# A change to a kernel

A Trainium2 kernel in raw Bass. Each change is traced through the code before it is run; then its result is given, and at the end why.

## The inputs

The reference program's inputs, by name, type and shape:

~~~text
x: float32 [6250, 256]
src: int32 [100000]
dst: int32 [100000]
edge_attr_12: float32 [100000, 12]
edge_attr_16: float32 [100000, 16]
edge_type_7: int32 [100000]
edge_type_8: int32 [100000]
edge_weight: float32 [100000]
L0_gnn_Ws1: float32 [256, 256]
L0_gnn_Wd1: float32 [256, 256]
L0_gnn_as1: float32 [8, 32]
L0_gnn_ad1: float32 [8, 32]
L0_gnn_We1: float32 [16, 256]
L0_gnn_ae1: float32 [8, 32]
L0_gnn_te1: float32 [7, 256]
L0_gnn_Wo1: float32 [256, 256]
L0_gnn_bo1: float32 [256]
L0_gnn_b1: float32 [256]
L0_gnn_lg1: float32 [256]
L0_gnn_lb1: float32 [256]
L0_gnn_Ws2: float32 [256, 256]
L0_gnn_Wd2: float32 [256, 256]
L0_gnn_as2: float32 [8, 32]
L0_gnn_ad2: float32 [8, 32]
L0_gnn_We2: float32 [16, 256]
L0_gnn_ae2: float32 [8, 32]
L0_gnn_te2: float32 [7, 256]
L0_gnn_Wo2: float32 [256, 256]
L0_gnn_bo2: float32 [256]
L0_gnn_b2: float32 [256]
L0_gnn_lg2: float32 [256]
L0_gnn_lb2: float32 [256]
L0_gnn_bng1: float32 [256]
L0_gnn_bnb1: float32 [256]
L0_gnn_bng2: float32 [256]
L0_gnn_bnb2: float32 [256]
L1_gnn_W_node_to_message: float32 [64, 256]
L1_gnn_W_radial_to_message: float32 [64, 12]
L1_gnn_W_lin1: float32 [64, 64]
L1_gnn_W_lin2: float32 [64, 64]
L1_gnn_b_lin2: float32 [64]
L1_gnn_W_message_to_node: float32 [256, 64]
L2_gnn_weight: float32 [8, 256, 256]
L2_gnn_sl_w: float32 [256, 256]
L2_gnn_sl_b: float32 [256]
L3_gnn_W: float32 [256, 256]
L3_gnn_a1: float32 [256, 1]
L3_gnn_a2: float32 [256, 1]
~~~

## The kernel

This version passes the check below. Parts that the changes do not touch are left out, as marked.

~~~python
from contextlib import ExitStack
import numpy as np
import concourse.bass as bass
from concourse import mybir
F32 = mybir.dt.float32
I32 = mybir.dt.int32
BF16 = mybir.dt.bfloat16
ALU = mybir.AluOpType
ACT = mybir.ActivationFunctionType
AX_X = mybir.AxisListType.X
P = 128
N_NODES = 6250
N_EDGES = 100000
D = 256
H = 8
C = D // H
# ... lines 17 to 21 left out
FILT = 64
# ... lines 23 to 27 left out
NT = -(-N_NODES // NPT)
# ... lines 29 to 36 left out
GROUP = 8
SETS = 4
BODY = GROUP * SETS
S = -(-(TE + NT - 1) // BODY) * BODY
NG = S // GROUP
# ... lines 42 to 49 left out
AGG = D + 2 * H + 1
# ... lines 51 to 78 left out
def buf_maker(nc, ctx, prefix):
    def sb(name, shape, dt=F32):
        return ctx.enter_context(nc.sbuf_tensor(f"{prefix}_{name}", shape, dt))
    def ps(name, shape):
        return ctx.enter_context(nc.psum_tensor(f"{prefix}_{name}", shape, F32))
# ... lines 84 to 88 left out
        sb, _ = buf_maker(nc, ctx, "const")
# ... lines 90 to 112 left out
def phase_index(nc, m, d, sem):
# ... lines 114 to 122 left out
    with ExitStack() as ctx:
        sb, ps = buf_maker(nc, ctx, "ix")
# ... lines 125 to 141 left out
        with nc.Block() as block:
# ... lines 143 to 153 left out
            def _(dve):
# ... lines 155 to 166 left out
                for v, pad in ((m.src_slot, 0), (m.rel_slot, 0), (m.w_slot, 0.0), (m.trow, 0), (m.nrow, NT - 1), (m.first, 0.0), (m.loc, -1.0), (m.loc_m, -1.0)):
# ... lines 168 to 170 left out
                for name, to in (("src", 1), ("dst", 0)):
                    ch.link(nc.vector.tensor_copy(x, flat(raw[name][:])))
                    floor_npt(flat(q[:]), x, t0, t1, wide_i[:])
                    ch.link(nc.vector.scalar_tensor_tensor(out=flat(rows[:, to, :, :]), in0=x, scalar=1.0, in1=flat(q[:]), op0=ALU.add, op1=ALU.add))
# ... lines 175 to 197 left out
                ch.do(nc.vector.tensor_copy(m.src_slot[:, 0:S], slot[:, 1, :]))
# ... lines 199 to 255 left out
def phase_edge_weights(nc, m, d, w, sem):
# ... lines 257 to 261 left out
    with ExitStack() as ctx:
        sb, ps = buf_maker(nc, ctx, "ew")
# ... lines 264 to 268 left out
        with nc.Block() as block:
            @block.sync
            def _(sp):
                sp.wait_ge(zeroed, 1)
                for l in range(2):
                    sp.dma_start(wt[0:EDIM, l, :], w[f"We{l + 1}"]).then_inc(loaded, 16)
                    sp.dma_start(wt[32:39, l, :], w[f"te{l + 1}"]).then_inc(loaded, 16)
                    sp.dma_start(ae[:, l, :], w[f"ae{l + 1}"].rearrange("h (o c) -> o (h c)", o=1).to_broadcast([39, D])).then_inc(loaded, 16)
            @block.vector
            def _(dve):
# ... lines 279 to 284 left out
                ch.do(nc.vector.tensor_reduce(m.fold[:, 0:2 * H], wt[:].rearrange("p l (h c) -> p (l h) c", c=C), AX_X, ALU.add))
# ... lines 286 to 296 left out
def phase_edge_terms(nc, m, d, sem):
# ... lines 298 to 306 left out
    copied = sem("terms_copied")
# ... lines 308 to 310 left out
    with ExitStack() as ctx:
        sb, ps = buf_maker(nc, ctx, "et")
# ... lines 313 to 315 left out
        turn = [sb(f"turn{h}", [P, HALF * Q]) for h in range(2)]
        psum = [ps(f"ps{h}", [P, HALF * Q]) for h in range(2)]
        with nc.Block() as block:
            @block.sync
            def _(sp):
                sp.wait_ge(zeroed, 2)
                with sp.Fori(0, NCH // 2) as it:
                    for b in range(2):
# ... lines 324 to 326 left out
                        sp.dma_start(ty[b][32:39, :], d.type7[0:1, bass.ds(n * (CH * P), CH * P)].to_broadcast([N_TYPES, CH * P])).then_inc(in_ready[b], 16)
                sp.wait_ge(copied, NCH * 2 + 2)
# ... lines 329 to 332 left out
            def _(dve):
# ... lines 334 to 340 left out
                def transposes(n):
                    for h in range(2):
                        dve.wait_ge(mm_ready, n * 2 + h + 5)
                        dve.wait_ge(copied, n * 2 + h + 1)
# ... lines 345 to 369 left out
            def _(act):
                act.sem_inc(copied, 2)
                act.sem_inc(turned, 2)
                with act.Fori(0, NCH // 2) as it:
                    for b in range(2):
                        for h in range(2):
                            n = it * 2 + b
                            act.wait_ge(turned, n * 2 + h + 3)
                            for l in range(2):
                                ins = nc.scalar.copy(terms[l][:, bass.ds(n * (CH * H) + h * (HALF * H), HALF * H)].rearrange("p (t h) -> p t h", h=H),
                                                     turn[h][:].rearrange("p (t k) -> p t k", k=Q)[:, :, l * H:(l + 1) * H])
                            ins.then_inc(copied, 1)
def phase_table_weights(nc, m, w, l, sem):
    loaded = sem("weights_loaded")
    step = sem("tw_step")
    with ExitStack() as ctx:
        sb, ps = buf_maker(nc, ctx, f"tw{l}")
# ... lines 387 to 389 left out
        with nc.Block() as block:
            @block.sync
            def _(sp):
                sp.dma_start(m.w_table[:, :, 0:D], w[f"Ws{l}"].rearrange("(k p) n -> p k n", p=P)).then_inc(loaded, 16)
                sp.dma_start(wd[:], w[f"Wd{l}"].rearrange("(k p) n -> p k n", p=P)).then_inc(loaded, 16)
                sp.dma_start(av[:, 0, :], w[f"ad{l}"].rearrange("h (o c) -> o (h c)", o=1).to_broadcast([P, D])).then_inc(loaded, 16)
                sp.dma_start(av[:, 1, :], w[f"as{l}"].rearrange("h (o c) -> o (h c)", o=1).to_broadcast([P, D])).then_inc(loaded, 16)
            @block.vector
            def _(dve):
# ... lines 399 to 404 left out
                for k in range(2):
                    ch.do(nc.vector.tensor_reduce(m.w_table[:, k, D:D + 2 * H], prod[:, k, :, :].rearrange("p a (h c) -> p (a h) c", c=C), AX_X, ALU.add))
# ... lines 407 to 420 left out
def phase_attention(nc, m, d, l, sem):
    x_ready = [sem(f"rows_gathered{b}") for b in range(SETS)]
    idx_ready = sem("index_ready")
    idx_pass = sem("index_pass")
# ... lines 425 to 436 left out
    shift_ready = sem("shifted")
    cols_ready = sem("max_columns")
    ex_ready = sem("exps")
    rhs_ready = sem("messages")
    o_ready = sem("slot_sums")
    copied = sem("sums_copied")
    acc_done = sem("added")
    row_stored = [sem(f"carry_stored{b}") for b in range(2)]
    zeroed = sem("agg_zeroed")
    acc_zeroed = sem("tables_zeroed")
    BANKS = 4
    with ExitStack() as ctx:
        sb, ps = buf_maker(nc, ctx, f"at{l}")
        x = [sb(f"x{b}", [P, GROUP, XW]) for b in range(SETS)]
        idx = [sb(f"idx{b}", [P, GROUP], I32) for b in range(SETS)]
        place = [sb(f"place{b}", [P, GROUP * P], BF16) for b in range(2)]
        terms = sb("terms", [P, TX * H])
# ... lines 454 to 460 stand in the diff
        shifted = sb("shifted", [P, GROUP, H])
        flag = sb("flag", [GROUP * H, P + 1])
        fwd = sb("fwd", [GROUP * H, P])
        mx = sb("mx", [GROUP * H, P])
# ... lines 465 to 490 stand in the diff
                def load_places(g, b):
                    sp.wait_ge(full_ready, g + 1)
                    sp.dma_start(place[b % 2][:], d.places[bass.ds(g * GROUP, GROUP), :].rearrange("(o s) p -> o (s p)", o=1).to_broadcast([P, GROUP * P])).then_inc(loc_ready[b % 2], 16)
                load_places(0, 0)
                load_places(1, 1)
                sp.dma_start(terms[:], d.terms[l - 1]).then_inc(terms_ready, 16)
                with sp.Fori(0, NG // 2 - 1) as it:
                    for b in range(2):
                        g = it * 2 + b
# ... lines 500 to 513 stand in the diff
            def _(pe):
                regs = [pe.alloc_register(f"pe_n{l}_{j}") for j in range(GROUP)]
                pe.sem_inc(ai_ready, 1)
                def dst_terms(g, b):
                    pe.load(regs, m.nrow[0:1, bass.ds(g * GROUP, GROUP)])
                    ns = [pe.snap(r, min_val=0, max_val=NT - 1) for r in regs]
                    pe.wait_ge(z_ready, g + 1)
                    pe.wait_ge(full_ready, g + 3)
                    for j in range(GROUP):
                        ins = nc.tensor.matmul(psA[:, j, :], fullT[:, j, :], m.a_ij[:, bass.ds(ns[j] * (2 * H) + H, H)], start=True, stop=True)
# ... lines 524 to 528 left out
                    nc.tensor.matmul(psX[:, 1, :], first[b % 2][:].rearrange("p j h -> p (j h)"), m.ident[:], start=True, stop=True).then_inc(xT_ready, 1)
                def turn_max(g, b):
                    pe.wait_ge(mT_ready, g + 2)
                    pe.wait_ge(cols_ready, g + 1)
                    nc.tensor.matmul(psM[:].rearrange("p j h -> p (j h)"), mx[:], m.ident[0:GROUP * H, 0:GROUP * H], start=True, stop=True).then_inc(m_ready, 1)
                def slot_sums(g, b, j):
# ... lines 535 to 540 stand in the diff
                turn_max(0, 0)
                dst_terms(1, 1)
                with pe.Fori(0, NTURN) as it:
                    for b in range(SETS):
                        g = it * SETS + b
# ... lines 546 to 558 left out
            def _(act):
                act.sem_inc(copied, BANKS)
                for b in range(2):
                    act.sem_inc(row_stored[b], 16)
                if l == 1:
                    for k in range(K_ACC):
                        act.dma_start(d.acc[k].rearrange("(c p) k -> p c k", p=P), m.zeros[:].unsqueeze(1).to_broadcast([P, NT + 1, D + 1])).then_inc(acc_zeroed, 16)
                regs = [act.alloc_register(f"act_n{l}_{j}") for j in range(GROUP)]
                act.wait_ge(terms_ready, 16)
                def tiles_of(g):
                    act.load(regs, m.nrow[0:1, bass.ds(g * GROUP, GROUP)])
                    ns = [act.snap(r, min_val=0, max_val=NT - 1) for r in regs]
                    return [nc.s_assert_within(g * GROUP + j - ns[j], 0, TX - 1, skip_runtime_bounds_check_because="node tiles are numbered so that this is an edge tile's number") for j in range(GROUP)]
                def pick_term(g, b, j, ts):
                    if j == 0:
                        act.wait_ge(pre_ready, g + 1)
                    ins = nc.scalar.copy(slot_terms[b % 2][:, j, :], terms[:, bass.ds(ts[j] * H, H)])
                    if j == GROUP - 1:
# ... lines 577 to 588 stand in the diff
                        pick_term(g, g, j, ts)
                exps(0, 0)
                with act.Fori(0, NTURN) as it:
                    for b in range(SETS):
                        g = it * SETS + b
                        act.wait_ge(row_stored[b % 2], it * 32 + (b // 2) * 16 + 16)
                        ts = tiles_of(g + 2)
# ... lines 596 to 605 left out
            def _(dve):
                regs = [dve.alloc_register(f"dve_n{l}_{j}") for j in range(GROUP)]
                nc.vector.memset(m.agg[:], 0.0).then_inc(zeroed, 1)
                nc.vector.memset(flag[:], 0.0).then_inc(zeroed, 1)
                dve.sem_inc(full_ready, 2)
                dve.sem_inc(z_ready, 1)
                dve.sem_inc(al_ready, 1)
# ... lines 613 to 619 stand in the diff
                    dve.load(regs, m.nrow[0:1, bass.ds(g * GROUP, GROUP)])
                    return [dve.snap(r, min_val=0, max_val=NT - 1) for r in regs]
                def onehotT(g, b, pair):
                    dve.wait_ge(loc_ready[b % 2], pair * 16 + 16)
                    dve.wait_ge(ai_ready, g + 1)
                    nc.vector.tensor_scalar(fullT[:].rearrange("p j e -> p (j e)"), place[b % 2][:], m.pidx[:, 0:1], None, ALU.is_equal).then_inc(full_ready, 1)
                def onehot(g, b):
                    at = bass.ds(g * GROUP, GROUP)
                    nc.vector.tensor_tensor(main[b % 2][:], m.iota[:, 0:P].unsqueeze(1).to_broadcast([P, GROUP, P]),
                                            m.loc_m[:, at].unsqueeze(2).to_broadcast([P, GROUP, P]), ALU.is_equal)
                def logits_1(g, b, turn):
                    nc.vector.tensor_copy(first[b % 2][:], m.first[:, bass.ds(g * GROUP, GROUP)].unsqueeze(2).to_broadcast([P, GROUP, H]))
                    dve.wait_ge(x_ready[b], turn * (16 * GROUP) + 16 * GROUP)
# ... lines 633 to 654 left out
                        nc.vector.tensor_tensor_scan(mx[:, ::-1], flag[:, P:0:-1], fwd[:, ::-1], -BIG, ALU.add, ALU.max).then_inc(mT_ready, 1)
                def shifts(g, b):
                    dve.wait_ge(m_ready, g + 1)
                    nc.vector.tensor_tensor(shifted[:], al[:], psM[:], ALU.subtract).then_inc(shift_ready, 1)
                    nc.vector.tensor_copy(x[b][:, :, D + 2 * H:AGG], first[b % 2][:, :, 0:1])
# ... lines 660 to 704 stand in the diff
                logits_1(0, 0, 0)
                logits_2(0, 0)
                logits_3(0, 0)
                onehotT(1, 1, 0)
                for step in range(3):
                    scans(0, 0, step)
                shifts(0, 0)
                for b in range(SETS):
                    period(b, b, 0, b > 0)
                with dve.Fori(1, NTURN) as it:
# ... lines 715 to 723 stand in the diff
    stored = sem("places_stored")
    with ExitStack() as ctx:
        sb, ps = buf_maker(nc, ctx, "pl")
        rows = sb("rows", [P, SCH, P], BF16)
        psum = [ps(f"ps{b}", [P, 4, P]) for b in range(2)]
        FULL = (S + 2 * GROUP) // P
        REST = (S + 2 * GROUP) % P
        with nc.Block() as block:
# ... lines 732 to 738 left out
            def _(dve):
# ... lines 740 to 742 left out
                nc.vector.tensor_copy(rows[0:REST, FULL, :], psum[1][0:REST, FULL - 4, :]).then_inc(copied, 1)
            @block.sync
            def _(sp):
                sp.wait_ge(copied, 1)
# ... lines 747 to 749 left out
def phase_carry(nc, m, d, l, cagg, sem):
# ... lines 751 to 757 left out
    ex_ready = sem("factors_ready")
    rows_ready = sem("rows_scaled")
    o_ready = sem("step_summed")
    acc_done = sem("step_added")
    W = SCH * P
    FULL = S // P
    BANKS = 4
    with ExitStack() as ctx:
        sb, ps = buf_maker(nc, ctx, f"cy{l}")
        rows = sb("rows", [P, SCH, AGG])
# ... lines 768 to 777 left out
        psO = [ps(f"psO{b}", [P, 512]) for b in range(BANKS)]
        with nc.Block() as block:
# ... lines 780 to 786 left out
            def _(pe):
# ... lines 788 to 798 left out
                for g in range(KS // GROUP):
                    pe.load(regs, m.step_chunk[0:1, g * GROUP:(g + 1) * GROUP])
                    cs = [pe.snap(r, min_val=0, max_val=SCH - 1) for r in regs]
                    for j in range(GROUP):
                        k = g * GROUP + j
                        if k >= BANKS:
                            pe.wait_ge(acc_done, k - BANKS + 1)
                        nc.tensor.matmul(psO[k % BANKS][:, 0:AGG], hot[:, k, :], rows[:].rearrange("p c k -> p (c k)")[:, bass.ds(cs[j] * AGG, AGG)], start=True, stop=True).then_inc(o_ready, 1)
            @block.scalar
            def _(act):
                act.wait_ge(diff_ready, 1)
                nc.scalar.activation(ex[:], diff[:], ACT.Exp).then_inc(ex_ready, 1)
            @block.vector
            def _(dve):
# ... lines 813 to 831 left out
                ch.do(nc.vector.tensor_tensor(hot[:], m.iota[:, 0:P].unsqueeze(1).to_broadcast([P, KS, P]), rel[:, 0, :].unsqueeze(2).to_broadcast([P, KS, P]), ALU.is_equal))
# ... lines 833 to 835 left out
                dve.wait_ge(ex_ready, 1)
                ch.wait()
                dve.wait_ge(diff_ready, 1)
                for c in range(SCH):
                    v = rows[:, c, 0:D].rearrange("p (h k) -> p h k", k=C)
                    ch.do(nc.vector.tensor_tensor(v, v, ex[:, c, :].unsqueeze(2).to_broadcast([P, H, C]), ALU.mult))
                ch.do(nc.vector.tensor_tensor(rows[:, :, D:D + H], rows[:, :, D:D + H], ex[:], ALU.mult))
                ch.do(nc.vector.tensor_tensor(rows[:, :, D + H:D + 2 * H], psB[0][:], f8[:], ALU.mult))
                nc.vector.tensor_copy(rows[:, :, D + 2 * H:AGG], f8[:, :, 0:1]).then_inc(rows_ready, 1)
                ch.wait()
                for g in range(KS // GROUP):
                    dve.load(regs, m.step_tile[0:1, g * GROUP:(g + 1) * GROUP])
                    ns = [dve.snap(r, min_val=0, max_val=NT - 1) for r in regs]
                    for j in range(GROUP):
                        k = g * GROUP + j
                        dve.wait_ge(o_ready, k + 1)
                        if k:
                            dve.wait_ge(acc_done, k)
                        to = cagg[:, bass.ds(ns[j] * AGG, AGG)]
                        nc.vector.tensor_tensor(to, to, psO[k % BANKS][:, 0:AGG], ALU.add).then_inc(acc_done, 1)
                dve.wait_ge(acc_done, KS)
def phase_factors(nc, m, d, l, cagg, fac, sem):
    step = sem("factor_step")
    diff_ready = sem("diff_ready")
    ex_ready = sem("exp_ready")
    with ExitStack() as ctx:
        sb, ps = buf_maker(nc, ctx, f"fa{l}")
# ... lines 863 to 866 left out
        agg = m.agg[:].rearrange("p (n k) -> p n k", k=AGG)
        cg = cagg[:].rearrange("p (n k) -> p n k", k=AGG)
        def bc(v):
            return v.to_broadcast([P, NT, H])
        with nc.Block() as block:
            @block.vector
            def _(dve):
# ... lines 874 to 877 left out
                ch.link(v.tensor_tensor(a[:], a[:], bc(m.self_term[:, (l - 1) * H:l * H].unsqueeze(1)), ALU.add))
                ch.link(v.scalar_tensor_tensor(out=mm[:, 2, :, :], in0=a[:], scalar=NEG_SLOPE, in1=a[:], op0=ALU.mult, op1=ALU.max))
                for k, src in enumerate((agg, cg)):
                    ch.link(v.tensor_scalar(t[:], bc(src[:, :, D + 2 * H:AGG]), 1.0, BIG, ALU.subtract, ALU.mult))
# ... lines 882 to 887 left out
                dve.wait_ge(ex_ready, 1)
# ... lines 889 to 897 left out
            def _(act):
                act.wait_ge(diff_ready, 1)
                nc.scalar.activation(fac[:].rearrange("p a n h -> p (a n h)"), mm[:].rearrange("p a n h -> p (a n h)"), ACT.Exp).then_inc(ex_ready, 1)
def phase_project(nc, m, d, w, l, cagg, fac, mv, sem):
# ... lines 902 to 908 left out
    o_ready = sem("projected")
# ... lines 910 to 913 left out
    with ExitStack() as ctx:
        sb, ps = buf_maker(nc, ctx, f"pj{l}")
# ... lines 916 to 924 left out
        psO = [ps(f"psO{b}", [P, D]) for b in range(2)]
        agg = m.agg[:].rearrange("p (n k) -> p n k", k=AGG)
        cg = cagg[:].rearrange("p (n k) -> p n k", k=AGG)
        with nc.Block() as block:
# ... lines 929 to 939 left out
            def _(dve):
# ... lines 941 to 946 left out
                def heads(a):
                    return a.rearrange("p n (h c) -> p n h c", c=C)
                def weigh(c, b, turn):
                    cs = bass.ds(c * CT, CT)
                    def f(k):
                        return fac[:, k, cs, :].unsqueeze(3).to_broadcast([P, CT, H, C])
# ... lines 953 to 985 left out
            def _(pe):
                pe.wait_ge(bias_ready, 1)
                pe.sem_inc(t_ready, 2 * CT)
                pe.sem_inc(o_ready, 2)
                with pe.Fori(0, NCK // 2) as it:
                    for b in range(2):
                        c = it * 2 + b
                        pe.wait_ge(sum_ready, c + 3)
                        for turned, t in CHUNK_ORDER:
# ... lines 995 to 1001 left out
                            else:
                                pe.wait_ge(t_copied, n + 3)
                                pe.wait_ge(kept, n + 1)
                                nc.tensor.matmul(psO[q][:], m.ones[0:1, :], bias[0:1, 0, :], start=True, stop=False)
                                for k in range(2):
                                    ins = nc.tensor.matmul(psO[q][:], sT[q][:, k, :], wo[:, k, :], start=False, stop=(k == 1))
                                ins.then_inc(o_ready, 1)
            @block.scalar
            def _(act):
                act.sem_inc(t_copied, 2)
                act.sem_inc(kept, 2)
                with act.Fori(0, NCK // 2) as it:
                    for b in range(2):
                        c = it * 2 + b
                        for turned, t in CHUNK_ORDER:
                            q = (b * CT + t) % 2
                            n = c * CT + t
                            if turned:
                                act.wait_ge(t_ready, n + 1 + 2 * CT)
                                act.wait_ge(o_ready, n + 1)
                                nc.scalar.copy(sT[q][:], psT[q][:]).then_inc(t_copied, 1)
                            else:
                                act.wait_ge(o_ready, n + 3)
                                nc.scalar.copy(m.agg[:, bass.ds(n * AGG, D)], psO[q][:]).then_inc(kept, 1)
def phase_norm(nc, m, d, w, l, h_dram, mv, bn, sem):
# ... lines 1027 to 1038 left out
    with ExitStack() as ctx:
        sb, ps = buf_maker(nc, ctx, f"nm{l}")
# ... lines 1041 to 1049 left out
        agg = m.agg[:].rearrange("p (n k) -> p n k", k=AGG)
# ... lines 1051 to 1058 left out
        with nc.Block() as block:
            @block.sync
            def _(sp):
                for k, name in enumerate((f"lg{l}", f"lb{l}", f"bng{l}", f"bnb{l}")):
                    sp.dma_start(par[:, k, :], w[name].rearrange("(o n) -> o n", o=1).to_broadcast([P, D])).then_inc(w_ready, 16)
# ... lines 1064 to 1081 left out
            def _(pe):
                pe.sem_inc(summed, 2)
                def sums(c, b, turn):
                    pe.wait_ge(sq_ready, c + 1)
                    for t in range(CT):
                        n = c * CT + t
                        first = isinstance(n, int) and n == 0
                        last = isinstance(n, int) and n == NT - 1
                        mask = m.node_mask[:, 1 if last else 0, :]
                        nc.tensor.matmul(psS[0][:], mask, m.agg[:, bass.ds(n * AGG, D)], start=first, stop=last, skip_group_check=True)
# ... lines 1092 to 1130 left out
def phase_rows(nc, m, d, kind, bn, weights, table, width, sem):
# ... lines 1132 to 1139 left out
    o_ready = sem("product_ready")
# ... lines 1141 to 1146 left out
    with ExitStack() as ctx:
        sb, ps = buf_maker(nc, ctx, f"rw{kind}")
# ... lines 1149 to 1156 left out
        psO = [ps(f"psO{b}", [P, total]) for b in range(2)]
        with nc.Block() as block:
# ... lines 1159 to 1209 left out
            def _(pe):
                pe.sem_inc(t_ready, 2 * CT)
                pe.sem_inc(o_ready, 2)
                with pe.Fori(0, NCK // 2) as it:
                    for b in range(2):
# ... lines 1215 to 1219 left out
                        for turned, t in CHUNK_ORDER:
# ... lines 1221 to 1227 left out
                            else:
# ... lines 1229 to 1232 left out
                                ins.then_inc(o_ready, 1)
            @block.scalar
            def _(act):
                act.sem_inc(t_copied, 2)
                act.sem_inc(o_copied, 2)
                with act.Fori(0, NCK // 2) as it:
                    for b in range(2):
# ... lines 1240 to 1244 left out
                        for turned, t in CHUNK_ORDER:
                            q = (b * CT + t) % 2
                            n = c * CT + t
                            if turned:
                                act.wait_ge(t_ready, n + 1 + 2 * CT)
                                act.wait_ge(o_ready, n + 1)
                                nc.scalar.copy(yT[q][:], psT[q][:]).then_inc(t_copied, 1)
                            else:
                                act.wait_ge(o_ready, n + 3)
# ... lines 1254 to 1257 left out
def phase_conv_weights(nc, m, w, sem):
    loaded = sem("weights_loaded")
    ready = sem("joined")
    step = sem("copied")
    with ExitStack() as ctx:
        sb, ps = buf_maker(nc, ctx, "cw")
# ... lines 1264 to 1269 left out
        psO = ps("psO", [FILT, D])
        psB = ps("psB", [1, D])
        with nc.Block() as block:
# ... lines 1273 to 1281 left out
            def _(pe):
# ... lines 1283 to 1286 left out
                nc.tensor.matmul(psO[:], l2[:], wmT[:], start=True, stop=True).then_inc(ready, 1)
# ... lines 1288 to 1300 left out
    turn = 2.0 * np.pi
    with ExitStack() as ctx:
        sb, _ = buf_maker(nc, ctx, "cut")
# ... lines 1304 to 1326 left out
def phase_sum_messages(nc, m, d, kind, table, slot_rows, sem):
    K = FILT if kind == "conv" else D + 1
    WIDE = FILT if kind == "conv" else D
    BANKS = 4
    x_ready = [sem(f"rows_gathered{b}") for b in range(SETS)]
    idx_ready = sem("index_ready")
    idx_pass = sem("index_pass")
# ... lines 1334 to 1337 left out
    msg_ready = sem("messages")
    o_ready = sem("slot_sums")
    acc_done = sem("added")
    zeroed = sem("zeroed")
    NTURN = NG // SETS
    with ExitStack() as ctx:
        sb, ps = buf_maker(nc, ctx, kind)
        x = [sb(f"x{b}", [P, GROUP, K]) for b in range(SETS)]
        idx = [sb(f"idx{b}", [P, GROUP], I32) for b in range(SETS)]
        hot = [sb(f"hot{b}", [P, GROUP, P]) for b in range(2)]
        psO = [ps(f"psO{b}", [P, 512]) for b in range(BANKS)]
# ... lines 1349 to 1353 left out
        with nc.Block() as block:
            @block.gpsimd
            def _(pool):
                def index(g, b, turn):
                    if not (isinstance(turn, int) and turn == 0):
                        pool.wait_ge(x_ready[b], turn * (16 * GROUP))
                        pool.sem_inc(idx_pass, 1)
                    nc.gpsimd.tensor_copy(idx[b][:], slot_rows[:, bass.ds(g * GROUP, GROUP)]).then_inc(idx_ready, 1)
                def gather(g, b, turn, reused=True, last=False):
                    if reused and kind == "conv":
                        pool.wait_ge(prod_ready, g - SETS + 3)
                    elif reused:
                        pool.wait_ge(o_ready, (g - SETS + 1) * GROUP)
                    else:
                        pool.wait_ge(zeroed, 2)
                    pool.wait_ge(idx_ready, g + 1)
                    pool.sem_inc(idx_pass, 1)
                    for j in range(GROUP):
                        if j == GROUP // 2 and not last:
                            index(g + 1, (b + 1) % SETS, turn + 1 if b == SETS - 1 else turn)
                        pool.indirect_dma_start(x[b][:, j, 0:WIDE], None, table,
                                                bass.IndirectOffsetOnAxis(ap=idx[b][:, j:j + 1], axis=0)).then_inc(x_ready[b], 16)
# ... lines 1376 to 1382 left out
                pool.wait_ge(x_ready[0], 16 * GROUP * (NTURN + 1))
# ... lines 1384 to 1398 left out
            def _(pe):
# ... lines 1400 to 1408 left out
                def sums(g, b, turn, j):
                    i = g * GROUP + j
                    if j == 0:
# ... lines 1412 to 1414 left out
                        else:
                            pe.wait_ge(x_ready[b], turn * (16 * GROUP) + 16 * GROUP)
                    pe.wait_ge(acc_done, i + 1)
                    rhs = msg[b % 2] if kind == "conv" else x[b]
                    nc.tensor.matmul(psO[j % BANKS][:, 0:K], hot[b % 2][:, j, :], rhs[:, j, :], start=True, stop=True).then_inc(o_ready, 1)
# ... lines 1420 to 1428 left out
                pe.wait_ge(o_ready, S)
            @block.vector
            def _(dve):
                regs = [dve.alloc_register(f"dve_{kind}_{j}") for j in range(GROUP)]
                nc.vector.memset(m.sums[:], 0.0).then_inc(zeroed, 1)
# ... lines 1434 to 1440 left out
                dve.sem_inc(acc_done, BANKS)
                dve.wait_ge(zeroed, 2)
                def onehots(g, b):
                    at = bass.ds(g * GROUP, GROUP)
                    nc.vector.tensor_tensor(hot[b % 2][:], m.iota[:, 0:P].unsqueeze(1).to_broadcast([P, GROUP, P]),
                                            m.loc[:, at].unsqueeze(2).to_broadcast([P, GROUP, P]), ALU.is_equal).then_inc(hot_ready, 1)
                def messages(g, b, turn):
                    at = bass.ds(g * GROUP, GROUP)
                    dve.wait_ge(x_ready[b], turn * (16 * GROUP) + 16 * GROUP)
                    dve.wait_ge(f_ready, g + 3)
                    nc.vector.tensor_tensor(prod[:], psF[b % 2][:], x[b][:], ALU.mult).then_inc(prod_ready, 1)
                    dve.wait_ge(prod_ready, g + 3)
                    nc.vector.tensor_tensor(msg[b % 2][:], prod[:], m.cut[:, at].unsqueeze(2).to_broadcast([P, GROUP, K]), ALU.mult).then_inc(msg_ready, 1)
                    dve.wait_ge(msg_ready, g + 1)
                def add(g, b, j, ns):
                    i = g * GROUP + j
                    dve.wait_ge(o_ready, i + 1)
                    dve.wait_ge(acc_done, i + BANKS)
                    to = m.sums[:, bass.ds(ns[j] * K, K)]
                    nc.vector.tensor_tensor(to, to, psO[j % BANKS][:, 0:K], ALU.add).then_inc(acc_done, 1)
# ... lines 1461 to 1463 left out
                with dve.Fori(0, NTURN) as it:
                    for b in range(SETS):
# ... lines 1466 to 1468 left out
                        ns = [dve.snap(r, min_val=0, max_val=NT - 1) for r in regs]
# ... lines 1470 to 1476 left out
                dve.wait_ge(acc_done, S + BANKS)
def phase_conv_out(nc, m, d, sem):
# ... lines 1479 to 1482 left out
    o_ready = sem("out_ready")
# ... lines 1484 to 1490 left out
    with ExitStack() as ctx:
        sb, ps = buf_maker(nc, ctx, "co")
# ... lines 1493 to 1500 left out
        psO = [ps(f"psO{b}", [P, D]) for b in range(2)]
        with nc.Block() as block:
# ... lines 1503 to 1516 left out
            def _(pe):
                pe.sem_inc(t_ready, 2)
                pe.sem_inc(o_ready, 2)
                with pe.Fori(0, NCK // 2) as it:
                    for turned, t in PAIR_ORDER:
# ... lines 1522 to 1527 left out
                        else:
# ... lines 1529 to 1531 left out
                            nc.tensor.matmul(psO[q][:], aT[q][:], m.w_conv_out[:], start=False, stop=True).then_inc(o_ready, 1)
            @block.scalar
            def _(act):
                act.sem_inc(t_copied, 2)
                def copies(n, q):
                    act.wait_ge(t_ready, n + 1)
                    nc.scalar.copy(a[q][:], m.sums[:, bass.ds(n * FILT, FILT)]).then_inc(a_ready, 1)
                    act.wait_ge(t_ready, n + 3)
                    act.wait_ge(o_ready, n + 1)
                    nc.scalar.copy(aT[q][:], psT[q][:]).then_inc(t_copied, 1)
# ... lines 1542 to 1556 left out
            def _(dve):
# ... lines 1558 to 1561 left out
                with dve.Fori(0, NCK // 2) as it:
                    for b in range(2):
# ... lines 1564 to 1567 left out
                        for t in range(CT):
                            n = c * CT + t
                            q = (b * CT + t) % 2
                            dve.wait_ge(o_ready, n + 3)
                            v.tensor_tensor(y[b][:, t, :], psO[q][:], x[b][:, t, :], ALU.add).then_inc(taken, 1)
# ... lines 1573 to 1576 left out
def phase_rel_tables(nc, m, d, w, sem):
# ... lines 1578 to 1581 left out
    o_ready = sem("product_ready")
# ... lines 1583 to 1587 left out
    PAIRS = N_REL // 2
    with ExitStack() as ctx:
        sb, ps = buf_maker(nc, ctx, "rt")
# ... lines 1591 to 1599 left out
        psO = [ps(f"psO{q}", [P, 2, D]) for q in range(PAIRS)]
        with nc.Block() as block:
# ... lines 1602 to 1624 left out
            def _(pe):
                pe.wait_ge(w_ready, 4 * 16)
                pe.sem_inc(t_ready, 1)
                pe.sem_inc(o_ready, 1)
                pe.sem_inc(base_ready, 1)
                with pe.Fori(0, NT // 2) as it:
                    for b in range(2):
# ... lines 1632 to 1643 left out
                        for q in range(PAIRS):
# ... lines 1645 to 1648 left out
                            ins.then_inc(o_ready, 1)
            def copy_pair(eng, copy, n, b, turn, q):
                eng.wait_ge(o_ready, n * PAIRS + q + 2)
                copy(rows[b][:, 2 * q:2 * q + 2, :], psO[q][:]).then_inc(o_copied[q % 2], 1)
            @block.scalar
            def _(act):
                act.sem_inc(t_copied, 1)
                act.sem_inc(o_copied[1], 2)
                with act.Fori(0, NT // 2) as it:
                    for b in range(2):
# ... lines 1659 to 1661 left out
                        nc.scalar.copy(hT[b][:], psT[:]).then_inc(t_copied, 1)
# ... lines 1663 to 1694 left out
def phase_gate(nc, m, d, w, sem):
# ... lines 1696 to 1708 left out
    o_ready = sem("support_ready")
    o_copied = sem("support_copied")
    gate_ready = sem("gate")
    with ExitStack() as ctx:
        sb, ps = buf_maker(nc, ctx, "ga")
# ... lines 1714 to 1725 left out
        psO = [ps(f"psO{b}", [P, 512]) for b in range(2)]
        sums = m.sums[:].rearrange("p (n k) -> p n k", k=D + 1)
        gated = m.gated[:].rearrange("p (n k) -> p n k", k=D + 1)
        with nc.Block() as block:
            @block.sync
            def _(sp):
                sp.dma_start(wsup[:, :, 0:D], w["s_W"].rearrange("(k p) n -> p k n", p=P)).then_inc(w_ready, 16)
                sp.dma_start(a2[:], w["s_a2"].rearrange("k o -> o k").to_broadcast([P, D])).then_inc(w_ready, 16)
# ... lines 1734 to 1749 left out
            def _(pe):
                pe.wait_ge(ws_ready, 1)
                pe.sem_inc(t_ready, 2 * CT)
                pe.sem_inc(o_ready, 2)
                with pe.Fori(0, NCK // 2) as it:
                    for b in range(2):
                        c = it * 2 + b
                        pe.wait_ge(y_done, c + 1)
                        for turned, t in CHUNK_ORDER:
# ... lines 1759 to 1765 left out
                            else:
# ... lines 1767 to 1770 left out
                                ins.then_inc(o_ready, 1)
            @block.scalar
            def _(act):
                act.sem_inc(t_copied, 2)
                act.sem_inc(o_copied, 2)
                with act.Fori(0, NCK // 2) as it:
                    for b in range(2):
# ... lines 1778 to 1780 left out
                        for turned, t in CHUNK_ORDER:
                            q = (b * CT + t) % 2
                            n = c * CT + t
                            if turned:
                                act.wait_ge(t_ready, n + 1 + 2 * CT)
                                act.wait_ge(o_ready, n + 1)
# ... lines 1787 to 1826 left out
def phase_scatter(nc, m, d, sem):
    K = D + 1
# ... lines 1829 to 1835 left out
    idx_ready = sem("index_ready")
# ... lines 1837 to 1844 left out
    NTURN = NG // SETS
    PER = 2
    with ExitStack() as ctx:
        sb, ps = buf_maker(nc, ctx, "sc")
# ... lines 1849 to 1859 left out
        idx = [sb(f"idx{b}", [P, GROUP], I32) for b in range(SETS)]
# ... lines 1861 to 1865 left out
        with nc.Block() as block:
# ... lines 1867 to 1887 left out
            def _(pe):
# ... lines 1889 to 1914 left out
                with pe.Fori(0, NTURN) as it:
                    for b in range(SETS):
                        g = it * SETS + b
                        pe.load(regs, m.nrow[0:1, bass.ds(g * GROUP, GROUP)])
                        ns = [pe.snap(r, min_val=0, max_val=NT - 1) for r in regs]
# ... lines 1920 to 2006 left out
def phase_last(nc, m, d, w, out, sem):
    K = D + 1
# ... lines 2009 to 2018 left out
    x_ready = [sem(f"x3_loaded{b}") for b in range(2)]
# ... lines 2020 to 2027 left out
        sb, _ = buf_maker(nc, ctx, "la")
# ... lines 2029 to 2129 left out
def build(nc, d, w, out):
    m = Mem()
    with ExitStack() as ctx:
        def sb(name, shape, dt=F32):
            return ctx.enter_context(nc.sbuf_tensor(name, shape, dt))
# ... lines 2135 to 2144 left out
        m.src_slot = sb("src_slot", [P, SX], I32)
# ... lines 2146 to 2186 left out
        for l in (1, 2):
            with ExitStack() as layer_ctx:
# ... lines 2189 to 2192 left out
                with ExitStack() as merge_ctx:
                    cagg = merge_ctx.enter_context(nc.sbuf_tensor(f"cagg{l}", [P, NT * AGG], F32))
# ... lines 2195 to 2206 left out
        with ExitStack() as conv_ctx:
            m.cut = conv_ctx.enter_context(nc.sbuf_tensor("cut", [P, SX], F32))
            m.sums = conv_ctx.enter_context(nc.sbuf_tensor("conv_sums", [P, NT * FILT], F32))
# ... lines 2210 to 2214 left out
        with nc.sbuf_tensor("gated", [P, NT * (D + 1)], F32) as m.gated:
            with nc.sbuf_tensor("rel_sums", [P, NT * (D + 1)], F32) as m.sums:
# ... lines 2217 to 2281 left out
~~~

## The check

Each version is built for the chip and then run in the instruction-level simulator with its race detector on. The run must end, and the outputs must be finite and agree with the reference within bounds. A version can fail by a data race, a semaphore race, a deadlock, NaN or inf, wrong values, a read of memory that it has not written, or a refusal by the build. The simulator fills memory that was never written with NaN and refuses most reads of bytes that still belong to an earlier tile. The race detector takes semaphore waits and drains, with what follows from them, as order. Queue order serves between TensorE's matmuls and transposes, except in the row-tile case below; on another engine it does not order a compute instruction's write after an earlier compute instruction's read, whatever the distance. It also counts as data races, when nothing orders them, two engines on one PSUM bank and 32-partition quadrant, reads included; two matmuls from different row tiles of one tiling mode into one bank and quadrant; and two Pool instructions in which different Q7 cores both read or both write the same 16 partitions, the cores being counted from each operand's start partition. A wait on an engine's compute instruction covers its earlier compute instructions. Most reads of SBUF or PSUM bytes last written under another tensor's name are refused, padding included.

## Change 1, to the kernel above

~~~diff
--- before.py
+++ after.py
@@ -454,7 +454,7 @@
         slot_terms = [sb(f"slot_terms{b}", [P, GROUP, H]) for b in range(2)]
         fullT = sb("fullT", [P, GROUP, P])
         main = [sb(f"main{b}", [P, GROUP, P]) for b in range(2)]
-        sums = [sb(f"sums{b}", [P, GROUP, AGG]) for b in range(2)]
+        row0 = [sb(f"row0{b}", [1, GROUP, AGG]) for b in range(2)]
         first = [sb(f"first{b}", [P, GROUP, H]) for b in range(2)]
         z = sb("z", [P, GROUP, H])
         al = sb("al", [P, GROUP, H])
@@ -465,26 +465,34 @@
         psA = ps("psA", [P, GROUP, H])
         psX = ps("psX", [GROUP * H, 2, P])
         psM = ps("psM", [P, GROUP, H])
+        psE = ps("psE", [P, GROUP, H])
         psO = [ps(f"psO{q}", [P, 512]) for q in range(BANKS)]
         NTURN = NG // SETS
         with nc.Block() as block:
             @block.gpsimd
             def _(pool):
-                def gather(g, b, reused):
+                def index(g, b, turn):
+                    if not (isinstance(turn, int) and turn == 0):
+                        pool.wait_ge(x_ready[b], turn * (16 * GROUP))
+                        pool.sem_inc(idx_pass, 1)
+                    nc.gpsimd.tensor_copy(idx[b][:], m.src_slot[:, bass.ds(g * GROUP, GROUP)]).then_inc(idx_ready, 1)
+                def gather(g, b, turn, reused, last=False):
                     if reused:
                         pool.wait_ge(o_ready, (g - SETS + 1) * GROUP)
-                    nc.gpsimd.tensor_copy(idx[b][:], m.src_slot[:, bass.ds(g * GROUP, GROUP)]).then_inc(idx_ready, 1)
                     pool.wait_ge(idx_ready, g + 1)
                     pool.sem_inc(idx_pass, 1)
                     for j in range(GROUP):
+                        if j == GROUP // 2 and not last:
+                            index(g + 1, (b + 1) % SETS, turn + 1 if b == SETS - 1 else turn)
                         pool.indirect_dma_start(x[b][:, j, 0:TABW], None, d.table[0:NR, :],
                                                 bass.IndirectOffsetOnAxis(ap=idx[b][:, j:j + 1], axis=0)).then_inc(x_ready[b], 16)
+                index(0, 0, 0)
                 for b in range(SETS):
-                    gather(b, b, False)
+                    gather(b, b, 0, False)
                 with pool.Fori(1, NTURN) as it:
                     for b in range(SETS):
-                        gather(it * SETS + b, b, True)
-                gather(NG, 0, True)
+                        gather(it * SETS + b, b, it, True)
+                gather(NG, 0, NTURN, True, last=True)
                 pool.wait_ge(x_ready[0], 16 * GROUP * (NTURN + 1))
             @block.sync
             def _(sp):
@@ -500,14 +508,14 @@
                         load_places(g + 2, b)
                         sp.wait_ge(copied, g * GROUP + GROUP + BANKS)
                         sp.dma_start(d.carry[bass.ds(g * GROUP, GROUP), :].rearrange("(o j) k -> o (j k)", o=1),
-                                     sums[b][0:1, :, :].rearrange("o j k -> o (j k)")).then_inc(row_stored[b], 16)
+                                     row0[b][:].rearrange("o j k -> o (j k)")).then_inc(row_stored[b], 16)
                 load_places(NG, 0)
                 load_places(NG + 1, 1)
                 for b in range(2):
                     g = NG - 2 + b
                     sp.wait_ge(copied, g * GROUP + GROUP + BANKS)
                     sp.dma_start(d.carry[g * GROUP:(g + 1) * GROUP, :].rearrange("(o j) k -> o (j k)", o=1),
-                                 sums[b][0:1, :, :].rearrange("o j k -> o (j k)")).then_inc(row_stored[b], 16)
+                                 row0[b][:].rearrange("o j k -> o (j k)")).then_inc(row_stored[b], 16)
                 for b in range(2):
                     sp.wait_ge(row_stored[b], 16 * (NG // 2 + 1))
             @block.tensor
@@ -535,6 +543,7 @@
                     i = g * GROUP + j
                     pe.wait_ge(rhs_ready, g * (GROUP // 2) + j // 2 + 1)
                     pe.wait_ge(copied, i + 1)
+                    pe.wait_ge(acc_done, i + 1)
                     nc.tensor.matmul(psO[j % BANKS][:, 0:AGG], main[b % 2][:, j, :], x[b][:, j, 0:AGG], start=True, stop=True).then_inc(o_ready, 1)
                 dst_terms(0, 0)
                 turn_logits(0, 0)
@@ -577,12 +586,13 @@
                         ins.then_inc(terms_picked, 1)
                 def exps(g, b):
                     act.wait_ge(shift_ready, g + 1)
+                    act.wait_ge(rhs_ready, g * (GROUP // 2))
+                    nc.scalar.activation(psE[:], shifted[:], ACT.Exp).then_inc(ex_ready, 1)
                     nc.scalar.activation(x[b][:, :, D:D + H], shifted[:], ACT.Exp).then_inc(ex_ready, 1)
                 def copy_sums(g, b, j):
                     i = g * GROUP + j
                     act.wait_ge(o_ready, i + 1)
-                    act.wait_ge(acc_done, i + 1)
-                    nc.scalar.copy(sums[b % 2][:, j, :], psO[j % BANKS][:, 0:AGG]).then_inc(copied, 1)
+                    nc.scalar.copy(row0[b % 2][:, j, :], psO[j % BANKS][0:1, 0:AGG]).then_inc(copied, 1)
                 for g in range(2):
                     ts = tiles_of(g)
                     for j in range(GROUP):
@@ -613,7 +623,7 @@
                 dve.sem_inc(pre_ready, 2)
                 dve.sem_inc(mT_ready, 1)
                 dve.sem_inc(cols_ready, 1)
-                dve.sem_inc(acc_done, 2 * GROUP)
+                dve.sem_inc(acc_done, BANKS)
                 mT_ch = Chain(dve, mT_step, 2)
                 dve.wait_ge(zeroed, 2)
                 def tiles_of(g):
@@ -660,45 +670,45 @@
                     nc.vector.tensor_tensor(x[b][:, :, D + H:D + 2 * H], psM[:], first[b % 2][:], ALU.mult).then_inc(cols_ready, 1)
                 def messages(g, b, j):
                     if j == 0:
-                        dve.wait_ge(ex_ready, g + 1)
+                        dve.wait_ge(ex_ready, 2 * g + 2)
                     v = x[b][:, j:j + 2, 0:D].rearrange("p j (h c) -> p j h c", c=C)
-                    nc.vector.tensor_tensor(v, v, x[b][:, j:j + 2, D:D + H].unsqueeze(3).to_broadcast([P, 2, H, C]), ALU.mult).then_inc(rhs_ready, 1)
+                    nc.vector.tensor_tensor(v, v, psE[:, j:j + 2, :].unsqueeze(3).to_broadcast([P, 2, H, C]), ALU.mult).then_inc(rhs_ready, 1)
                 def add(g, b, j, ns):
                     i = g * GROUP + j
+                    dve.wait_ge(o_ready, i + 1)
                     dve.wait_ge(copied, i + 1 + BANKS)
-                    dve.wait_ge(acc_done, i + 2 * GROUP)
+                    dve.wait_ge(acc_done, i + BANKS)
                     to = m.agg[:, bass.ds(ns[j] * AGG, AGG)]
-                    nc.vector.tensor_tensor(to, to, sums[b % 2][:, j, :], ALU.add).then_inc(acc_done, 1)
+                    nc.vector.tensor_tensor(to, to, psO[j % BANKS][:, 0:AGG], ALU.add).then_inc(acc_done, 1)
                 def period(g, b, turn, last_added):
                     g1, b1 = g + 1, (b + 1) % SETS
                     t1 = turn + 1 if b1 == 0 else turn
                     b0 = (b - 1) % SETS
                     if last_added:
                         ns = tiles_of(g - 1)
-                    def add_before(*js):
-                        if last_added:
-                            for j in js:
-                                add(g - 1, b0, j, ns)
                     messages(g, b, 0)
+                    if last_added:
+                        add(g - 1, b0, 4, ns)
+                        add(g - 1, b0, 5, ns)
                     logits_1(g1, b1, t1)
-                    add_before(0)
+                    messages(g, b, 2)
                     logits_2(g1, b1)
-                    messages(g, b, 2)
+                    if last_added:
+                        add(g - 1, b0, 6, ns)
+                        add(g - 1, b0, 7, ns)
+                    ns = tiles_of(g)
+                    messages(g, b, 4)
                     logits_3(g1, b1)
-                    add_before(1)
-                    messages(g, b, 4)
-                    add_before(2)
+                    add(g, b, 0, ns)
+                    add(g, b, 1, ns)
+                    messages(g, b, 6)
                     scans(g1, b1, 0)
-                    add_before(3)
+                    add(g, b, 2, ns)
+                    add(g, b, 3, ns)
                     scans(g1, b1, 1)
                     scans(g1, b1, 2)
-                    messages(g, b, 6)
-                    add_before(4)
+                    onehotT(g + 2, b + 2, turn * 2 + (b + 2) // 2)
                     shifts(g1, b1)
-                    add_before(5)
-                    onehotT(g + 2, b + 2, turn * 2 + (b + 2) // 2)
-                    add_before(6)
-                    add_before(7)
                     onehot(g1, b1)
                 onehotT(0, 0, 0)
                 onehot(0, 0)
@@ -715,9 +725,9 @@
                     for b in range(SETS):
                         period(it * SETS + b, b, it, True)
                 ns = tiles_of(NG - 1)
-                for j in range(GROUP):
+                for j in range(GROUP // 2, GROUP):
                     add(NG - 1, SETS - 1, j, ns)
-                dve.wait_ge(acc_done, S + 2 * GROUP)
+                dve.wait_ge(acc_done, S + BANKS)
 def phase_places(nc, m, d, sem):
     turned = sem("places_turned")
     copied = sem("places_copied")
~~~

### Trace

1. The hunks in order.
 - `sums` [P, 8, 273] becomes `row0` [1, 8, 273], two of each.
 - PSUM gains `psE` [P, 8, 8].
 - Pool: the index copy moves into `index()`, issued half a gather ahead, with a new wait on `x_ready`.
 - SP stores from `row0`.
 - PE `slot_sums` gains a wait on `acc_done`.
 - ACT `exps` writes `psE` and then x, with two `ex_ready` increments; `copy_sums` copies partition 0 only and drops its `acc_done` wait.
 - DVE: `acc_done` starts at 4 instead of 16; `messages` reads `psE`; `add` reads `psO`; `period` is reordered; the tail adds only slots 4 to 7.

2. Space. AGG = 256 + 16 + 1 = 273. A `row0` takes 8·273·4 = 8736 bytes of a partition's range, as a `sums` did, so SBUF does not grow. In PSUM: psA, psX (1024 bytes), psM, psE and four psO. At one bank each that is 8 of 8. Could the small tensors be packed instead? Packed, the old psO[0] would start at 256 + 1024 + 256 = 1536, and its 1092-byte matmul output would cross the 2 KiB bank, against the one-bank rule the Trainium skill gives in "PSUM — Partial Sum Buffer". Bank placement fits the passing code, and eight banks suffice unless an unseen PSUM tensor is live.

3. Operands. `nc.scalar.copy(row0[...], psO[...][0:1, 0:AGG])` reads and writes fp32 at partition 0. `psE` is an fp32 ACT write. `messages` and `add` each have one PSUM input and one SBUF input on DVE, which is allowed. The DMA reads all 8 rows of `row0`, and `copied` >= g·8+12 means all eight copies of group g have finished. No unwritten byte is read.

4. Index prefetch. `index(0,0,0)` makes `idx_ready` 1, and gather 0 waits for 1. At its j = 4, `index(1,1,0)` makes it 2. Gather 3 calls `index(4, 0, 1)`, which waits `x_ready[0]` >= 128: the eight DMAs of gather 0, the last readers of `idx[0]`. In the middle, gather (it, b=3) asks for turn it+1 of set 0, with value (it+1)·128, the total of turns 0 to it. Gather NG−1 issues `index(NG, 0, NTURN)`, and the last gather issues none. Can a different increment meet the wait? The next turn's DMAs on that set are issued later by the same Pool program, so exactly those increments are needed. The x buffer itself is still guarded by `o_ready` >= (g−3)·8.

5. `row0` reuse. ACT waits `row_stored[b % 2]` at it·32+(b//2)·16+16. With the initial 16, g=0 needs 16, g=2 needs 32 (store 0), g=4 needs 48 (stores 0 and 2). DVE no longer reads this buffer, so the dropped `acc_done` wait guarded nothing that remains.

6. psO banks. PE writes slot i. ACT waits `o_ready` i+1 and copies. DVE waits `o_ready` i+1 and `copied` i+5; with `copied` starting at 4, that means copy i is done. ACT and DVE reads of one bank are thus ordered. PE's slot i+4 waits `copied` i+5 and `acc_done` i+5; with `acc_done` starting at 4, add i is done. Slot 0 passes with 4 >= 1; slot 4 needs 5, that is, add 0. The bank is exclusive throughout.

7. Accumulation. `add` waits `acc_done` i+4: adds 0 to i−1 finished, so read-modify-writes of one tile of `m.agg` do not overlap. Period 0 adds slots 0–3; period 1 adds 4–7 of group 0, then 0–3 of group 1; the tail adds 4–7 of NG−1. That is S adds, ending at S+4, the value the final wait asks for.

8. `psE` and `ex_ready`. Group 0 brings `ex_ready` to 2 and `messages(0,·,0)` waits 2; group g waits 2g+2, so both activations are complete (ACT is strict FIFO). `exps(g)` waits `rhs_ready` >= 4g: all four message ops of group g−1 have read `psE`. For g=0 that is 0. `shifts(g+1)` overwrites `shifted` only after DVE waited 2g+2 in the same period, so neither activation is still reading it. The x columns D:D+H reach PE through `ex_ready` and then `rhs_ready`. Any unseen `ex_ready` consumer is not judged.

9. Reordered DVE work. `onehot(g1)` overwrites `main[(g+1)%2]`, last read by slot sums of g−1; `add(g-1, b0, 7, ns)` earlier in the period waited for the last of them. `onehotT(g+2)` moves before `shifts`, but its own waits, `loc_ready` and `ai_ready` >= g+3 (dst_terms up to g+1, with the initial 1), guard `fullT`. The logits and scan helpers are also called in the prologue without adds between them, so within one group they do not need the interleaved adds for order. `first` is rewritten by `logits_1(g+1)` after `shifts(g-1)`: that bumped `cols_ready` to g+1, which `turn_max(g)` awaited before `shifts(g)`.

10. Does the shorter ring deadlock? Slots 0–3 of group g need adds 4–7 of g−1; slots 4–7 need adds 0–3 of g. DVE in period g issues messages 0, adds (g−1, 4 and 5), messages 2, adds (g−1, 6 and 7), messages 4, logits_3, adds (g, 0 and 1), messages 6, scan 0, adds (g, 2 and 3), scans 1 and 2, shifts. Slots of g−1 need only adds up to (g−1, 3), issued in period g−1, so the early adds can be met. Slot 0 needs add (g−1, 4), slot 2 needs add (g−1, 6); both precede `add(g, b, 0, ns)`.

11. The PE side is delicate. `scans(g1, b1, 0)` needs `turn_logits(g1)`, and slot 6 needs add 2, which comes after scan 0. Must `turn_logits` precede slot 6 on PE? Before the change, messages 6 stood after all scans and slot 6 waited on it, so the passing order already has that. `turn_max(g1)` waits for scan 2, now behind adds 0–3; PE must issue slots 0–3 before `turn_max`. Its loop lines 546 to 558 are left out, so that is not settled. Nothing printed contradicts it.

12. ACT and SP. `exps(g+1)` waits for `shifts(g+1)`, which now sits behind copies 0–3 of g; the ACT loop (lines 596 to 605) is also left out. SP's `load_places(g+2)` follows the store of g−1, needing copies up to slot 7 of g−1, which need add (g−1, 3) from the previous period. No cycle there.

13. Weighing. No race, wrong count or illegal operand follows from the printed lines. The riskiest new access is DVE's read of `psO` beside ACT's and PE's; `copied` i+1+BANKS and PE's `acc_done` i+1 close it. The remaining risk is a cycle through the unseen PE or ACT loop order, or an unseen PSUM tensor. A pass is forecast.

Verdict before the run: it passes the check (chance of passing: 82 in 100).

### Result

The version passed the check. It also gave the right result on a Trainium2 chip.

## Why change 1 passed

A near version failed with a data race:

~~~text
PsumBankConflict: PSUM bank conflict (core 0): DVE READ(at1_psO0) and the earlier Activation READ(at1_psO0) both use PSUM bank 4, partitions 0-31, and nothing orders them: the earlier instruction is Activation instruction #288 and engine DVE is only synchronized with Activation instructions through #287.
Prior Instruction I-2763 : ACT TensorCopy wait:S[at1_slot_sums]>=R[Activation_tmp_2760] out=[dt.float32@at1_row00_set:[[2184, 1], [1, 273]]] in=[dt.float32@at1_psO0_set:[[512, 1], [1, 273]]]  update:S[at1_sums_copied]++1
[cut]
~~~

From that version to this one:

~~~diff
--- before.py
+++ after.py
@@ -466,5 +466,5 @@
         psX = ps("psX", [GROUP * H, 2, P])
         psM = ps("psM", [P, GROUP, H])
-        psE = ps("psE", [P, 2, GROUP, H])
+        psE = ps("psE", [P, GROUP, H])
         psO = [ps(f"psO{q}", [P, 512]) for q in range(BANKS)]
         NTURN = NG // SETS
@@ -587,5 +587,6 @@
                 def exps(g, b):
                     act.wait_ge(shift_ready, g + 1)
-                    nc.scalar.activation(psE[:, b % 2, :, :], shifted[:], ACT.Exp).then_inc(ex_ready, 1)
+                    act.wait_ge(rhs_ready, g * (GROUP // 2))
+                    nc.scalar.activation(psE[:], shifted[:], ACT.Exp).then_inc(ex_ready, 1)
                     nc.scalar.activation(x[b][:, :, D:D + H], shifted[:], ACT.Exp).then_inc(ex_ready, 1)
                 def copy_sums(g, b, j):
@@ -672,8 +673,9 @@
                         dve.wait_ge(ex_ready, 2 * g + 2)
                     v = x[b][:, j:j + 2, 0:D].rearrange("p j (h c) -> p j h c", c=C)
-                    nc.vector.tensor_tensor(v, v, psE[:, b % 2, j:j + 2, :].unsqueeze(3).to_broadcast([P, 2, H, C]), ALU.mult).then_inc(rhs_ready, 1)
+                    nc.vector.tensor_tensor(v, v, psE[:, j:j + 2, :].unsqueeze(3).to_broadcast([P, 2, H, C]), ALU.mult).then_inc(rhs_ready, 1)
                 def add(g, b, j, ns):
                     i = g * GROUP + j
                     dve.wait_ge(o_ready, i + 1)
+                    dve.wait_ge(copied, i + 1 + BANKS)
                     dve.wait_ge(acc_done, i + BANKS)
                     to = m.agg[:, bass.ds(ns[j] * AGG, AGG)]
~~~

The most fragile place is the new `add`, where DVE reads `psO[j % BANKS]` while ACT's `copy_sums` reads partition 0 of the same bank. Both are released by one event, the slot matmul: each has `wait_ge(o_ready, i + 1)`. DVE's `acc_done` wait orders only its own earlier adds. What keeps ACT and DVE apart is `dve.wait_ge(copied, i + 1 + BANKS)`: `copied` starts at 4 and rises by one per copy, so i + 5 means copy i has finished.

The near version lacks exactly that line. Its message names an ACT copy into `at1_row00` and a DVE read of `at1_psO0`, bank 4, partitions 0-31, with DVE synchronized only through Activation #287 while the copy is #288. The `psE` edits do not touch that pair.

In the starting kernel DVE added from `sums` in SBUF, so only ACT read these banks after PE.

The deciding rule, that two engines on one bank and 32-partition quadrant conflict, reads included, is stated by the check and shown by the message. The Trainium skill's PSUM page also measures ScalarE-read against VectorE-read as an error on trn2. The near version on a chip: not run.

PE's `pe.wait_ge(acc_done, i + 1)` closes the other side, since slot i + 4 needs i + 5, which add i supplies.

The trace in hindsight. Step 6 decided it: it tied `copied` i+5 to copy i being done, and the near version's message shows the conflict when that wait is absent. Step 2 reasoned to one bank per PSUM tensor; the message's bank 4 for `at1_psO0` agrees with psA, psX, psM, psE before it. Steps 11 and 12 rested on the left-out PE and ACT loops, and step 9 on left-out logits and scan bodies and on the prologue's call order. The pass settles, in the simulator, the doubts about a cycle and about an unseen PSUM tensor; the separate chip run gave the right result.

To carry over. When a change makes a second engine read a PSUM bank directly instead of an SBUF copy, check that the two readers, where they share a 32-partition quadrant, are ordered against each other and not merely after the same producing matmul.
